# Audio tower: gated convolution mixer, causal attention, gated three-expert attention

A Trainium2 kernel in raw Bass, and a series of changes to it. Each change is traced through the code, then its result is given.

The kernel pipelines four batch items through stages M, A and F: a prologue, a first pass, a loop over `MID` and two closing passes each issue a fixed list of keys on every engine. The tensor engine writes matmuls and transposes into three PSUM ring tensors and `acc`, the scalar and Vector engines empty them, GpSimd does elementwise work and set-up constants, and the sync engine issues the loads, stores and relayouts through DRAM. `filled` and `emptied` counts, turned into per-item wait values by `Tally`, order the ring; further semaphores order the buffers in SBUF. Constants are written before or in the prologue: `made` and `consts` count GpSimd's memsets and selects, `zeroed` counts the Vector engine's constant memsets, and `w_in` and `w_all` count the weight loads.

## The inputs

The reference program's inputs, by name, type and shape:

~~~text
x: float32 [4, 750, 192]
L0_tok_W_in: float32 [384, 192]
L0_tok_conv_w: float32 [384, 1, 4]
L0_tok_conv_b: float32 [384]
L0_tok_W_x: float32 [384, 384]
L0_tok_W_z: float32 [384, 384]
L0_tok_W_out: float32 [192, 384]
L0_tok_gamma: float32 [192]
L0_tok_beta: float32 [192]
L0_attn_w_attn: float32 [576, 192]
L0_attn_b_attn: float32 [576]
L0_attn_w_proj: float32 [192, 192]
L0_attn_b_proj: float32 [192]
L0_ffn_Wqk: float32 [192, 384]
L0_ffn_bqk: float32 [384]
L0_ffn_Wv: float32 [3, 192, 64]
L0_ffn_bv: float32 [3, 64]
L0_ffn_conv_w: float32 [64, 1, 3]
L0_ffn_conv_b: float32 [64]
L0_ffn_glob: float32 [4, 64]
L0_ffn_pos_bias: float32 [64, 64]
L0_ffn_Wg1: float32 [192, 32]
L0_ffn_bg1: float32 [32]
L0_ffn_Wg2: float32 [32, 3]
L0_ffn_bg2: float32 [3]
L0_ffn_Wp: float32 [192, 192]
L0_ffn_bp: float32 [192]
~~~

## The kernel

This version passes the check below. Parts that the changes do not touch are left out, as marked.

~~~python
from contextlib import ExitStack
import concourse.bass as bass
from concourse import mybir
F32 = mybir.dt.float32
F32R = mybir.dt.float32r
BF16 = mybir.dt.bfloat16
ACT = mybir.ActivationFunctionType
ALU = mybir.AluOpType
AX = mybir.AxisListType
B, T, D = 4, 750, 192
DI = 2 * D
TAPS = 4
P, NT = 125, 6
KH, NK = 96, 2
MI = DI // 128
H, DH = 12, 16
HG, NG = 4, 3
E, HD, GH = 3, 64, 32
VS = 32
SPLIT = 500
C0 = 512 - SPLIT
RING = 3
NEG = -1.0e30
QPARTS = (0, 0, 0, 1, 1, 2)
KPARTS = (0, 1, 2, 0, 1, 0)
STACK = DH * len(QPARTS)
QRUNS = ((0, 3, 0, True), (3, 2, 1, True), (5, 1, 2, True))
KRUNS = ((0, 3, 0, False), (3, 2, 0, False), (5, 1, 0, False))
QK_ORDER = (0, NK, 1, NK + 1)
HT = H // NK
MPARTS = 2
LAG, END_LAG, TURN_LAG = 0, 1, 1
F_LEAD = 2
HOLD = 3
AHEAD = 5
M_HOLD = 2
TURN = 3
def cuts(a, z):
    return [(s, e) for s, e in ((a, min(z, SPLIT)), (max(a, SPLIT), z)) if s < e]
HEADS = {"s1": tuple(1024 // max(256, 1 << (P * (i + 1) - 1).bit_length()) for i in range(NT)),
         "s2": tuple(1024 // max(256, 1 << (P * (NT - i) - 1).bit_length()) for i in range(NT))}
def steps(st, kind, g):
    if st == "F":
        return [(st, kind, g, i, 0) for i in range(NT)]
    return [(st, kind, g, i, h) for i in range(NT) for h in range(0, HG, HEADS[kind][i])]
def heads_in_tiles(g):
    out = []
    for h in range(HG * g, HG * (g + 1)):
        if out and h // HT == out[-1][0]:
            out[-1][2] += 1
        else:
            out.append([h // HT, h % HT, 1, h - HG * g])
    return out
A_STEPS = len(steps("A", "s1", 0))
# ... lines 55 to 84 left out
GROUPS = [("A", 0), ("A", 1), ("F", 0), ("F", 1), ("F", 2), ("A", 2)]
SLOT = (0, 1, 1)
A1_AT, F_AT, A2_AT = A_STEPS, 2 * A_STEPS, 2 * A_STEPS + E * NT
EARLIEST = {("A", 1): lambda k: HOLD + k * (A_STEPS - HOLD - AHEAD) // A_STEPS,
# ... lines 89 to 123 left out
F_FROM, F_TO = 2, 38
M_FROM = 2
LD_AHEAD = 8
O_FROM = 6
# ... lines 128 to 154 left out
def checked(order):
    at = {k: n for n, k in enumerate(order)}
    assert at["A", "pv", NG - 1, NT - 1] < at["M", "v", 0]
    assert max(at[steps("A", "s2", 0)[-1]], at["M", "pw", 1]) < at["M", "ld", 0] < at["M", "s1", 0, 0, 0]
    assert at["A", "mt", NG - 1] < at["M", "s1", 0, 0, 0] and at["A", "s1", 2, 0, 0] > at["A", "ld", 2]
    if order is MID:
        assert max(at["F", "lo", 0, 2], at["F", "vg", NT // 2 - 1]) < at["M", "xt", 0]
        assert at["F", "g3"] < at["F", "yt", 0] and at["F", "lo", 0, 2] < at["F", "s1", 0, 0, 0]
    for st in "MAF":
        assert [k for k in order if k[0] == st] in ([], [k for k in MID if k[0] == st])
MID = order_of("MAF", F_TO)
PROLOGUE = [k for k in MID if k[0] == "M"]
FIRST = order_of("MA", M_FROM)
LAST = [k for k in MID if k[0] != "M"]
EPILOGUE = [k for k in MID if k[0] == "F"]
checked(MID)
checked(FIRST)
EMPTIER = {("M", n): "dve" for n in ("s1", "mt")}
# ... lines 173 to 178 left out
def in_ring(k):
    return k[:2] in EMPTIER
UNITS = {st: [k for k in MID if k[0] == st and in_ring(k)] for st in "MAF"}
FILL_AT = {k: n + 1 for ks in UNITS.values() for n, k in enumerate(ks)}
EMPTY_AT, EMPTY_PER = {}, {}
# ... lines 184 to 188 left out
SPLIT_AT = {n: c + 1 for c, n in enumerate(k[2] for k in MID if k[:2] == ("F", "hi"))}
class Tally:
    def __init__(self, sem, per, start=0):
        self.sem, self.per, self.start = sem, per, start
    def at(self, b, k):
        i, off = b
        return self.sem, i * self.per + (off * self.per + self.start + k)
class Pass:
    def __init__(self, order, i):
        self.order = order
        self.first = order is PROLOGUE
        self.b = {"M": (i, 2), "A": (i, 1), "F": (i, 0)}
        self.stages = {k[0] for k in order}
        self.groups = [g for g in GROUPS if g[0] in self.stages]
        self.products = [k for k in order if k[1] == "pv"]
        units = [k for k in order if in_ring(k)]
        self.slot = {k: n % RING for n, k in enumerate(units)}
        self.old = {k: units[n - RING] for n, k in enumerate(units) if n >= RING}
O_IN = 0
O_QK = O_IN + DI
O_V = O_QK + 2 * D
O_PROJ = O_V + D
O_FQK = O_PROJ + D
O_VG = O_FQK + 2 * D
O_WP = O_VG + D + GH
W96 = O_WP + D
O_X = 0
O_Z = O_X + DI
O_OUT = O_Z + DI
W128 = O_OUT + D
C_CONV = 0
C_QK = C_CONV + MI * (TAPS + 1)
C_FQK = C_QK + 2 * NK
C_FC = C_FQK + E
COLS = C_FC + 4
R_GAMMA = 0
R_BETA = R_GAMMA + D
R_BV = R_BETA + D
R_BPROJ = R_BV + D
R_BV2 = R_BPROJ + D
R_BG1 = R_BV2 + D
R_BP = R_BG1 + GH
R_WG2 = R_BP + D
R_BG2 = R_WG2 + E * GH
ROWS = R_BG2 + E
CONSTS = (-0.5, 0.5, -1.0, D / (D - 1.0), 1e-6, 1e-5)
N_CONSTS, N_MADE = 5, 4 + len(CONSTS)
NSTAT = 2 * NT + 1
def audio_tower(nc, x, w96, w128, cols, rows, out):
    with ExitStack() as ctx:
        def sb(name, shape, dt=F32):
            return ctx.enter_context(nc.sbuf_tensor(name, shape, dt))
        def sem(name):
            return ctx.enter_context(nc.semaphore(name))
        def tally(name, per, start=0):
            return Tally(sem(name), per, start)
        W = sb("W", [KH, NK, W96])
        W3 = sb("W3", [128, MI, W128])
        Cc = sb("Cc", [128, COLS])
        R = sb("R", [P, ROWS])
        idf = sb("idf", [128, 128])
        idb = sb("idb", [128, 128], BF16)
        mask_q = sb("mask_q", [P, P + 1], BF16)
        mask_k = sb("mask_k", [P, P + 1], BF16)
        expo = sb("expo", [P, len(CONSTS), NT])
        xin = sb("xin", [P, NT, D])
        stats = sb("stats", [P, 3, NT, 6])
# ... lines 256 to 262 left out
        h1 = sb("h1", [P, NT, D])
        qs = sb("qs", [STACK + MPARTS, 2, HG, T], BF16)
        ks = sb("ks", [STACK + MPARTS, 2, HG, T], BF16)
        va_ = sb("vaug", [P, NT, H, VS])
# ... lines 267 to 288 left out
        def over(tensors):
            with ExitStack() as stage:
                return [stage.enter_context(nc.sbuf_tensor(n, s, dt)) for n, s, dt in tensors]
# ... lines 292 to 302 left out
        stackd = nc.dram_tensor("stackd", [B, 2 * NK, len(QPARTS), KH, T], BF16, kind="Internal").ap()
        rowsd = nc.dram_tensor("rowsd", [NG, MPARTS * HG * NT, P], BF16, kind="Internal").ap()
        rowsf = nc.dram_tensor("rowsf", [E, 2 * NT, P], F32, kind="Internal").ap()
        ps = [ctx.enter_context(nc.psum_tensor(f"ps{n}", [128, 1024], F32)) for n in range(RING)]
        acc = ctx.enter_context(nc.psum_tensor("acc", [128, 1024], F32))
# ... lines 308 to 350 left out
        def ring(p, key):
            return ps[p.slot[key]]
        def filled_at(p, key):
            return filled[key[0]].at(p.b[key[0]], FILL_AT[key])
        def emptied_at(p, key):
            return emptied[key[0], EMPTIER[key[:2]]].at(p.b[key[0]], EMPTY_AT[key])
        def free_at(p, key):
            return emptied_at(p, p.old[key])
        def one(ap, b):
            i, off = b
            return ap[i + off:i + off + 1] if isinstance(i, int) else ap[off:][bass.ds(i, 1)]
        def passes(eng, run):
            run(Pass(PROLOGUE, -2), None)
            run(Pass(FIRST, -1), Pass(PROLOGUE, -2))
            with eng.Fori(0, B - 2) as i:
                run(Pass(MID, i), Pass(MID, i - 1))
            run(Pass(LAST, B - 2), Pass(MID, B - 3))
            run(Pass(EPILOGUE, B - 1), Pass(LAST, B - 2))
        M_END = ("M", "v", NT // 2 - 1)
        A_END = ("A", "p", NT // 2 - 1)
        F_END = ("F", "p2", NT // 2 - 1)
        @block.sync
        def _(sp):
            def run(p, before):
                for key in p.order:
                    st, what = key[:2]
                    b = p.b[st]
                    if key == ("M", "x"):
                        if before:
                            sp.wait_ge(*filled_at(before, ("M", "xt", NK - 1)))
                        if "F" in p.stages:
                            sp.wait_ge(*stored.at(p.b["F"], 0))
                        sp.dma_start(xin[:, :, :], one(x, b).rearrange("o (n p) d -> p (o n) d", p=P)
                                     ).then_inc(x_in.sem, 16)
                    elif what == "pw":
                        n = key[2]
                        tile = QK_ORDER[n]
                        sp.wait_ge(*split.at(b, 4 * (n + 1)))
                        for r, count, part, spread in QRUNS if tile < NK else KRUNS:
                            src = parts[:, n % 2, part:part + 1, :].to_broadcast([KH, count, T]) if spread \
                                else parts[:, n % 2, part:part + count, :]
                            sp.dma_start(one(stackd, b)[:, tile, r:r + count].rearrange("o r p t -> p (o r) t"), src
                                         ).then_inc(stack_w[n].sem, 16)
                    elif what == "ld":
                        g = key[2]
                        if "A" in p.stages:
                            sp.wait_ge(*filled_at(p, steps("A", "s2", {"M0": 0, "A2": 1, "M1": NG - 1}[f"{st}{g}"])[-1]))
                        if st == "M":
                            for n in ((0, 1), (2, 3))[g]:
                                sp.wait_ge(*stack_w[n].at(b, 48))
                        for side, dst in enumerate((qs, ks)):
                            for tile, h, count, to in heads_in_tiles(g):
                                sp.dma_start(dst[0:STACK, SLOT[g], to:to + count, :],
                                             one(stackd, b)[:, side * NK + tile].rearrange(
                                                 "o r (i h) t -> (o r i) h t", h=HT)[:, h:h + count, :]
                                             ).then_inc(stack_r[g].sem, 16)
                    elif what == "md":
                        g = key[2]
                        sp.wait_ge(*emptied_at(p, (st, "mt", g)))
                        if st != "F":
                            sp.dma_start(rowsd[g], mrow[:, :]).then_inc(mrow_w[g].sem, 16)
                            sp.wait_ge(*mrow_w[g].at(b, 16))
                            sp.dma_start(qs[STACK:STACK + MPARTS, SLOT[g], :, :],
                                         rowsd[g].rearrange("(a h t) c -> a h (t c)", a=MPARTS, h=HG)
                                         ).then_inc(mrows[g].sem, 16)
                        else:
                            sp.dma_start(rowsf[g], mfrow[:, :].bitcast(F32)).then_inc(mfrow_w[g].sem, 16)
                            sp.wait_ge(*mfrow_w[g].at(b, 16))
                            sp.dma_start(qb[HD:HD + 2, g, :].bitcast(F32), rowsf[g].rearrange("(a t) c -> a (t c)", a=2)
                                         ).then_inc(mfrows[g].sem, 16)
                    elif what == "st":
                        sp.wait_ge(*emptied_at(p, F_END))
                        sp.dma_start(one(out, b)[:, 0:P * (NT - 1), :].rearrange("o (n p) d -> p (o n) d", p=P),
                                     xin[:, 0:NT - 1, :]).then_inc(stored.sem, 16)
                        sp.dma_start(one(out, b)[:, P * (NT - 1):T - 1, :].rearrange("o (n p) d -> p (o n) d", p=P - 1),
                                     xin[0:P - 1, NT - 1:NT, :]).then_inc(stored.sem, 16)
                    if p.first and key == ("M", "x"):
                        sp.dma_start(W[:, :, 0:DI], w96[:, :, 0:DI]).then_inc(w_in, 16)
                        sp.dma_start(Cc[:, :], cols).then_inc(w_in, 16)
                        sp.dma_start(W3[:, :, :], w128).then_inc(w_all, 16)
                        sp.dma_start(R[:, :], rows).then_inc(w_all, 16)
                        sp.dma_start(W[:, :, DI:W96], w96[:, :, DI:W96]).then_inc(w_all, 16)
            passes(sp, run)
            sp.wait_ge(stored.sem, 32 * (B + 1))
        @block.tensor
        def _(pe):
            def turn(p, key, src):
                d = ring(p, key)
                for i in range(NT):
                    c = C0 + P * i
                    mm = nc.tensor.transpose(d[0:KH, c:c + P], src[:, i, :], idf[0:P, 0:P])
                return mm
            def by_feature(p, key, w, src, m):
                d = ring(p, key)
                n = len(w)
                for s, e in cuts(0, T):
                    for k in range(n):
                        mm = nc.tensor.matmul(d[0:m, C0 + s:C0 + e], w[k], src[k][:, s:e],
                                              start=(k == 0), stop=(k == n - 1))
                return mm
            def by_token(p, key, src, w, width):
                d = ring(p, key)
                n = len(w)
                for o in range(2):
                    i = 2 * key[2] + o
                    for k in range(n):
                        mm = nc.tensor.matmul(d[0:P, 512 * o:512 * o + width], src[k][:, P * i:P * (i + 1)], w[k],
                                              start=(k == 0), stop=(k == n - 1))
                return mm
# ... lines 460 to 498 left out
            def times_values(st, g, i):
                for s, e in cuts(P * i, T):
                    for h in range(HG if st == "A" else 1):
                        if st == "A":
                            w, m0, m1 = va_[:, i, HG * g + h, :], VS * h, VS * (h + 1)
                        else:
                            w, m0, m1 = v2[:, i, g, :], 0, HD + 1
                        mm = nc.tensor.matmul(acc[m0:m1, C0 + s:C0 + e], w, pt[:, i % 2, h, s:e],
                                              start=(i == 0), stop=(P * (i + 1) == e))
                return mm
            def result_turn(d, st, g):
                m = 128 if st == "A" else HD + 1
                for t in range(NT):
                    c = 512 * (t // 3) + 128 * (t % 3)
                    mm = nc.tensor.transpose(d[0:P, c:c + m], ysb[0:m, GROUPS.index((st, g)) % 2, P * t:P * (t + 1)],
                                             idf[0:m, 0:m])
                return mm
            def wk(o, n):
                return [W[:, k, o:o + n] for k in range(NK)]
            def tiles_of(t, n=NK):
                return [t[:, k, :] for k in range(n)]
            def run(p, before):
                if before:
                    pe.wait_ge(*emptied_at(before, M_END if "A" not in before.stages else A_END))
                for key in p.order:
                    st, what = key[:2]
                    b = p.b[st]
                    n = key[2] if len(key) > 2 else None
                    if in_ring(key) and key in p.old:
                        pe.wait_ge(*free_at(p, key))
                    if what == "xt":
                        pe.wait_ge(*x_in.at(b, 16))
                        mm = turn(p, key, xin[:, :, KH * n:KH * (n + 1)])
                    elif what == "xe":
                        if p.first:
                            pe.wait_ge(w_in, 32)
                        pe.wait_ge(*emptied_at(p, ("M", "xt", NK - 1)))
                        mm = by_feature(p, key, wk(O_IN + 128 * n, 128), tiles_of(xT), 128)
                    elif what in ("xg", "zg"):
                        if p.first:
                            pe.wait_ge(w_all, 48)
                        pe.wait_ge(*mixed.at(b, MI))
                        o = 128 * n + (O_X if what == "xg" else O_Z)
                        mm = by_feature(p, key, [W3[:, k, o:o + 128] for k in range(MI)], tiles_of(cv, MI), 128)
                    elif what == "y":
# ... lines 544 to 546 left out
                        pe.wait_ge(*normed[1].at(b, 1))
                        mm = turn(p, key, hn[:, :, KH * n:KH * (n + 1)])
                    elif what == "qk":
                        pe.wait_ge(*emptied_at(p, ("M", "nt", NK - 1)))
                        mm = by_feature(p, key, wk(O_QK + KH * QK_ORDER[n], KH), tiles_of(nT), KH)
                    elif what == "v":
                        mm = by_token(p, key, tiles_of(nT), wk(O_V, D), D)
                    elif what == "s1":
                        if key[3:] == (0, 0):
                            if p.first:
                                pe.wait_ge(consts, N_CONSTS)
                                pe.wait_ge(made, N_MADE)
                                pe.wait_ge(zeroed, 8)
                            if st != "F":
                                pe.wait_ge(*stack_r[n].at(b, stack_r[n].per))
                            else:
                                pe.wait_ge(*lo.at(b, SPLIT_AT[n]))
                        mm = maxima_scores(ring(p, key), *(key[:1] + key[2:]))
                    elif what == "mt":
                        if st != "F":
                            pe.wait_ge(*msplit.at(b, 2 * (n + 1)))
                            mm = nc.tensor.transpose(ring(p, key)[0:KH, C0:C0 + P], m3[:, n % 2, :], idf[0:P, 0:P])
                        else:
                            pe.wait_ge(*mfsplit.at(b, 2 * (n + 1)))
                            mm = nc.tensor.transpose(ring(p, key)[0:KH, C0:C0 + P], mf[:, n % 2, :], idf[0:P, 0:P])
                    elif what == "s2":
                        if key[3:] == (0, 0):
# ... lines 574 to 578 left out
                    elif what == "pv":
                        if key[3] == 0:
                            at = p.groups.index((st, n))
                            if at:
                                other, g = p.groups[at - 1]
                                pe.wait_ge(*y_out[other].at(p.b[other], g + 1))
                            if st == "A" and n == 0:
                                pe.wait_ge(*emptied[("M", "dve")].at(b, EMPTY_AT["M", "v", NT // 2 - 1]))
                            if st == "F" and n == 0:
                                pe.wait_ge(*emptied_at(p, ("F", "vg", NT // 2 - 1)))
                        pe.wait_ge(*emptied_at(p, [k for k in steps(st, "s2", n) if k[3] == key[3]][-1]))
# ... lines 590 to 606 left out
                        mm = by_token(p, key, tiles_of(nT2), wk(O_VG, D + GH), D + GH)
                    elif what == "o2":
                        pe.wait_ge(*emptied_at(p, ("F", "yt", E - 1)))
                        mm = turn(p, key, ynf[:, :, KH * n:KH * (n + 1)])
                    elif what == "p2":
                        pe.wait_ge(*emptied_at(p, ("F", "o2", NK - 1)))
                        mm = by_token(p, key, tiles_of(yT), wk(O_WP, D), D)
                    if in_ring(key):
                        mm.then_inc(filled[st].sem, 1)
            pe.wait_ge(consts, 1)
            passes(pe, run)
        @block.scalar
        def _(act):
            def run(p, before):
                def row(key, m=128):
                    return ring(p, key)[0:m, C0:C0 + T]
                for key in p.order:
                    st, what = key[:2]
                    b = p.b[st]
                    n = key[2] if len(key) > 2 else None
                    if in_ring(key) and EMPTIER[key[:2]] == "act":
                        act.wait_ge(*filled_at(p, key))
                    if what == "xt":
# ... lines 630 to 724 left out
                    if in_ring(key) and EMPTIER[key[:2]] == "act":
                        ins.then_inc(emptied[st, "act"].sem, 1)
            act.wait_ge(w_in, 32)
            passes(act, run)
        @block.vector
        def _(dve):
            def tiles(ap):
                return ap.unsqueeze(1).to_broadcast([P, NT, ap.shape[-1]])
            def moments(b, n, src):
                for t in range(NT):
                    nc.vector.bn_stats(stats[:, n, t, :], src[:, t, :]).then_inc(stat[n].sem, 1)
                dve.wait_ge(*stat[n].at(b, NT))
                nc.vector.memset(begun[:, n:n + 1], 0.0).then_inc(stat[n].sem, 1)
                for t in range(NT):
                    nc.vector.bn_aggr(mv[:, n, t, :], stats[:, n, t:t + 1, :]).then_inc(stat[n].sem, 1)
            def normalise(n, dst, src):
                for t in range(NT):
                    last = nc.vector.tensor_scalar(dst[:, t, :], src[:, t, :], mv[:, n, t, 0:1], rs[:, n, t:t + 1],
                                                   ALU.subtract, ALU.mult)
                last.then_inc(normed[n].sem, 1)
            def gate(b, part):
                def step(k, ins):
                    ins.then_inc(gate_v.sem, 1)
                    if k not in (4, 7, 16):
                        dve.wait_ge(*gate_v.at(b, k))
                def over(ap):
                    return ap.unsqueeze(2).to_broadcast([P, NT, E])
# ... lines 752 to 773 left out
                    step(9, nc.vector.tensor_tensor(z[:, 5, :, 0], q[2], q[1], ALU.is_le))
                    step(10, nc.vector.tensor_tensor(z[:, 4, :, 2], c[4], z[:, 5, :, 0], ALU.mult))
                    step(11, nc.vector.tensor_scalar(z[:, 6], z[:, 4], -1.0, 1.0, ALU.mult, ALU.add))
                    dve.wait_ge(*gate_a.at(b, 2))
                    step(12, nc.vector.tensor_tensor(z[:, 8], z[:, 3], z[:, 6], ALU.mult))
                    step(13, nc.vector.tensor_reduce(zs[:, 0], z[:, 8], AX.X, ALU.add))
                    step(14, nc.vector.reciprocal(zs[:, 1], zs[:, 0]))
                    step(15, nc.vector.tensor_tensor(z[:, 10], z[:, 8], over(zs[:, 1]), ALU.mult))
                    step(16, nc.vector.tensor_copy(z[:, 9, :, 0], zs[:, 0]))
            def constant_parts(k):
                if k == 0:
                    nc.vector.memset(m3[:, :, :], 0.0).then_inc(zeroed, 1)
                    nc.vector.memset(mf[:, :, :], 0.0).then_inc(zeroed, 1)
                elif k == 1:
                    nc.vector.memset(va_[:, :, :, :], 0.0).then_inc(zeroed, 1)
                elif k == 2:
                    nc.vector.memset(qb[HD:KH, :, :].bitcast(F32), 0.0).then_inc(zeroed, 1)
                elif k == 3:
                    nc.vector.memset(kb[HD:KH, :, :].bitcast(F32), 0.0).then_inc(zeroed, 1)
                elif k == 5:
                    dve.wait_ge(zeroed, 5)
                    nc.vector.memset(kb[HD:HD + 2, :, :].bitcast(F32), -1.0).then_inc(zeroed, 1)
                    nc.vector.memset(va_[:, :, :, DH:DH + 1], 1.0).then_inc(zeroed, 1)
                    nc.vector.memset(v2[:, :, :, HD:HD + 1], 1.0).then_inc(zeroed, 1)
            def run(p, before):
                def pair(key, w):
                    return ring(p, key)[0:P, :].rearrange("p (o c) -> p o c", o=2)[:, :, 0:w]
                for key in p.order:
                    st, what = key[:2]
                    b = p.b[st]
                    n = key[2] if len(key) > 2 else None
                    if p.first and what in ("xg", "zg"):
                        constant_parts(2 * n + (what == "zg"))
                    if in_ring(key) and EMPTIER[key[:2]] == "dve":
                        dve.wait_ge(*filled_at(p, key))
                    if what == "pad":
                        dve.wait_ge(*emptied_at(p, ("M", "xt", NK - 1)))
                        nc.vector.memset(xe[:, :, 0:1], 0.0)
                        nc.vector.memset(xe[:, :, T + 1:T + TAPS - 1], 0.0).then_inc(padded.sem, 1)
                    elif st == "M" and what == "cv":
                        if key[3] == 0:
                            dve.wait_ge(*emptied_at(p, ("M", "xe", n)))
# ... lines 816 to 818 left out
                        if k == 0:
                            nc.vector.tensor_scalar(cv[:, n, :], xe[:, n, 0:T], Cc[:, w:w + 1],
                                                    Cc[:, w + TAPS:w + TAPS + 1], ALU.mult, ALU.add
                                                    ).then_inc(tap.sem, 1)
                        else:
                            dve.wait_ge(*tap.at(b, TAPS * n + k))
                            nc.vector.scalar_tensor_tensor(cv[:, n, :], xe[:, n, k:k + T], Cc[:, w + k:w + k + 1],
                                                           cv[:, n, :], ALU.mult, ALU.add).then_inc(tap.sem, 1)
                    elif what == "h":
                        dve.wait_ge(*tanhs.at(b, n + 1))
                        nc.vector.scalar_tensor_tensor(cv[:, n, :], tg[:, n % 2, :], 1.0, cv[:, n, :],
                                                       ALU.add, ALU.mult).then_inc(mixed.sem, 1)
                    elif what in ("xg", "zg"):
                        o = what == "zg"
                        dve.wait_ge(*tanhs.at(b, MI + 2 * n + o + 1))
                        if o and n >= 2:
                            dve.wait_ge(*gated.at(b, n - 1))
                        ins = nc.vector.scalar_tensor_tensor(sg[:, n % 2, :] if o else gT[:, n, 0:T], tg[:, o, :], 1.0,
                                                             ring(p, key)[:, C0:C0 + T], ALU.add, ALU.mult)
                    elif what == "m0":
                        if p.first:
                            dve.wait_ge(w_all, 48)
                            dve.wait_ge(zeroed, 8)
                        dve.wait_ge(*emptied_at(p, ("M", "y", NT // 2 - 1)))
                        moments(b, 0, y)
                    elif what == "n0":
                        dve.wait_ge(*stat[0].at(b, NSTAT))
                        for t in range(NT):
                            last = nc.vector.scalar_tensor_tensor(t1[:, t, :], y[:, t, :], mv[:, 0, t, 0:1],
                                                                  R[:, R_GAMMA:R_GAMMA + D], ALU.subtract, ALU.mult)
                        last.then_inc(affine.sem, 1)
                        dve.wait_ge(*var[0].at(b, 4))
# ... lines 851 to 860 left out
                    elif what == "n1":
                        dve.wait_ge(*var[1].at(b, 2))
                        normalise(1, hn, h0)
                    elif what == "sp":
                        k = key[3]
                        whole, part, rest = f[:, n % 2, :], parts[:, n % 2], fr[:, :]
# ... lines 867 to 989 left out
                    elif what == "p2":
# ... lines 991 to 996 left out
                        ins = nc.vector.tensor_tensor(xin[:, 2 * n:2 * n + 2, :], pair(key, D), h1[:, 2 * n:2 * n + 2, :],
                                                      ALU.add)
                    if in_ring(key) and EMPTIER[key[:2]] == "dve":
                        ins.then_inc(emptied[st, "dve"].sem, 1)
                    if what == "s1" and st != "F" and key == steps(st, "s1", n)[-1]:
                        dve.wait_ge(*emptied_at(p, key))
                        c = HG * NT
                        nc.vector.tensor_copy(mb[:, :], m3[:, n % 2, 0:c]).then_inc(msplit.sem, 1)
                        dve.wait_ge(*msplit.at(b, 2 * n + 1))
                        nc.vector.tensor_tensor(m3[:, n % 2, c:2 * c], m3[:, n % 2, 0:c], mb[:, :], ALU.subtract
                                                ).then_inc(msplit.sem, 1)
                    elif what == "s1" and st == "F" and key[3] == NT - 1:
                        dve.wait_ge(*emptied_at(p, key))
                        nc.vector.tensor_copy(mfr[:, :], mf[:, n % 2, 0:NT]).then_inc(mfsplit.sem, 1)
                        dve.wait_ge(*mfsplit.at(b, 2 * n + 1))
                        nc.vector.tensor_tensor(mf[:, n % 2, NT:2 * NT], mf[:, n % 2, 0:NT], mfr[:, :], ALU.subtract
                                                ).then_inc(mfsplit.sem, 1)
            nc.vector.memset(begun[:, :], 0.0).then_inc(stored.sem, 32)
            dve.wait_ge(w_in, 32)
            passes(dve, run)
        @block.gpsimd
        def _(pool):
            def select(dst, base, step, channel, fill, op=ALU.is_ge):
                nc.gpsimd.affine_select(out=dst, in_=dst, compare_op=op, fill=fill, base=base,
                                        pattern=[[step, dst.shape[-1]]], channel_multiplier=channel
                                        ).then_inc(consts, 1)
            def tiles(ap):
                return ap.unsqueeze(1).to_broadcast([P, NT, ap.shape[-1]])
            def run(p, before):
                for key in p.order:
                    st, what = key[:2]
                    b = p.b[st]
                    if what == "b0":
                        if "A" in before.stages:
                            pool.wait_ge(*emptied_at(before, A_END))
                        pool.wait_ge(*affine.at(b, 2))
                        nc.gpsimd.tensor_tensor(h0b[:, :, :], h0[:, :, :], tiles(R[:, R_BPROJ:R_BPROJ + D]), ALU.add
                                                ).then_inc(h0b_ok.sem, 1)
                    elif what == "g":
                        n = key[2]
                        pool.wait_ge(*emptied_at(p, ("M", "zg", n)))
                        nc.gpsimd.tensor_tensor(gT[:, n, 0:T], gT[:, n, 0:T], sg[:, n % 2, :], ALU.mult
                                                ).then_inc(gated.sem, 1)
                    elif what == "r0":
                        pool.wait_ge(*stat[0].at(b, NSTAT))
                        nc.gpsimd.tensor_tensor(va[:, 0, :], mv[:, 0, :, 1], expo[:, 3, :], ALU.mult
                                                ).then_inc(var[0].sem, 1)
                        pool.wait_ge(*var[0].at(b, 1))
                        nc.gpsimd.tensor_tensor(sd[:, :], va[:, 0, :], expo[:, 1, :], ALU.pow).then_inc(var[0].sem, 1)
                        pool.wait_ge(*var[0].at(b, 2))
                        nc.gpsimd.tensor_tensor(sde[:, :], sd[:, :], expo[:, 4, :], ALU.add).then_inc(var[0].sem, 1)
                        pool.wait_ge(*var[0].at(b, 3))
                        nc.gpsimd.tensor_tensor(rs[:, 0, :], sde[:, :], expo[:, 2, :], ALU.pow).then_inc(var[0].sem, 1)
                    elif what in ("r1", "rs"):
                        n = 1 if what == "r1" else 2
                        pool.wait_ge(*stat[n].at(b, NSTAT))
                        nc.gpsimd.tensor_tensor(va[:, n, :], mv[:, n, :, 1], expo[:, 5, :], ALU.add
                                                ).then_inc(var[n].sem, 1)
                        pool.wait_ge(*var[n].at(b, 1))
                        nc.gpsimd.tensor_tensor(rs[:, n, :], va[:, n, :], expo[:, 0, :], ALU.pow
                                                ).then_inc(var[n].sem, 1)
                    elif what == "bo":
                        pool.wait_ge(*normed[2].at(b, 1))
                        nc.gpsimd.tensor_tensor(h1[:, :, :], h1[:, :, :], tiles(R[:, R_BP:R_BP + D]), ALU.add
                                                ).then_inc(h1b_ok.sem, 1)
                    elif what == "gp":
                        pool.wait_ge(*relu.at(b, 1))
                        for e in range(E):
                            nc.gpsimd.tensor_tensor(gm[:, e], gt[:, 1], tiles(R[:, R_WG2 + GH * e:R_WG2 + GH * (e + 1)]),
                                                    ALU.mult).then_inc(gate_p.sem, 1)
            nc.gpsimd.memset(idf[:, :], 0.0).then_inc(made, 1)
            pool.wait_ge(made, 1)
            select(idf[:, :], 0, -1, 1, 1.0, ALU.not_equal)
            for t in (idb, mask_q, mask_k):
                nc.gpsimd.memset(t[:, :], 0.0).then_inc(made, 1)
            for n, v in enumerate(CONSTS):
                nc.gpsimd.memset(expo[:, n, :], v).then_inc(made, 1)
            pool.wait_ge(made, N_MADE)
            select(idb[:, :], 0, -1, 1, 1.0, ALU.not_equal)
            select(mask_q[:, :], 0, -1, 1, NEG)
            select(mask_k[:, :], -1, 1, -1, NEG)
            pool.wait_ge(consts, N_CONSTS - 1)
            nc.gpsimd.memset(ks[STACK:STACK + MPARTS, :, :, :], -1.0).then_inc(consts, 1)
            pool.wait_ge(consts, N_CONSTS)
            passes(pool, run)
def kernel(x, **w):
    import numpy as np
    import concourse.bacc as bacc
    from concourse.bass_utils import run_bass_kernel_spmd
    w = {k[3:]: np.asarray(v) for k, v in w.items()}
    x = np.ascontiguousarray(x)
    def contract(mats, n, p):
        a = np.concatenate(mats, axis=1)
        return np.ascontiguousarray(a.reshape(n, p, -1).transpose(1, 0, 2))
    wqk, bqk = w["ffn_Wqk"], w["ffn_bqk"]
    both = [wqk[:, HD * n:HD * (n + 1)] for e in range(E) for n in (e, E + e)]
    qk = np.arange(2 * D).reshape(2 * NK, HT, DH).transpose(0, 2, 1).reshape(-1)
    w96 = contract([w["tok_W_in"].T, w["attn_w_attn"][qk].T, w["attn_w_attn"][2 * D:].T, w["attn_w_proj"].T, *both,
                    *w["ffn_Wv"], w["ffn_Wg1"], w["ffn_Wp"]], NK, KH)
    w128 = contract([w["tok_W_x"].T, w["tok_W_z"].T, w["tok_W_out"].T], MI, 128)
    cols = np.zeros((128, COLS), np.float32)
    conv = np.concatenate([w["tok_conv_w"][:, 0, :], w["tok_conv_b"][:, None]], axis=1)
    cols[:, C_CONV:C_QK] = conv.reshape(MI, 128, TAPS + 1).transpose(1, 0, 2).reshape(128, -1)
    cols[:KH, C_QK:C_FQK] = w["attn_b_attn"][qk].reshape(2 * NK, KH).T
    cols[:, C_FQK:C_FC] = bqk.reshape(2, E, HD).transpose(0, 2, 1).reshape(128, E)
    cols[:HD, C_FC:C_FC + 3] = w["ffn_conv_w"][:, 0, :]
    cols[:HD, C_FC + 3] = w["ffn_conv_b"]
    row = np.concatenate([w["tok_gamma"], w["tok_beta"], w["attn_b_attn"][2 * D:], w["attn_b_proj"],
                          w["ffn_bv"].reshape(-1), w["ffn_bg1"], w["ffn_bp"],
                          w["ffn_Wg2"].T.reshape(-1), w["ffn_bg2"]])
    rows = np.ascontiguousarray(np.broadcast_to(row, (P, ROWS)))
    nc = bacc.Bacc("TRN2", target_bir_lowering=False, num_devices=1)
    arrays = {"x_dram": x, "w96_dram": w96, "w128_dram": w128, "cols_dram": cols, "rows_dram": rows}
    aps = [nc.dram_tensor(n, a.shape, mybir.dt.from_np(a.dtype), kind="ExternalInput").ap()
           for n, a in arrays.items()]
    out = nc.dram_tensor("out_dram", (B, T - 1, D), F32, kind="ExternalOutput").ap()
    audio_tower(nc, *aps, out)
    r = run_bass_kernel_spmd(nc, [arrays], core_ids=[0])
    return r.results[0]["out_dram"]
~~~

## The check

Each version is built for the chip and then run in the instruction-level simulator with its race detector on. The run must end, and the outputs must be finite and agree with the reference within bounds. A version can fail by a data race (a PSUM bank conflict among them), a semaphore race, a deadlock, NaN or inf, wrong values, a read of memory that it has not written, or a refusal by the build. The simulator fills memory that was never written with NaN and refuses most reads of bytes that still belong to an earlier tile.

## Change 1, to the kernel above

~~~diff
--- before.py
+++ after.py
@@ -1077,7 +1077,6 @@
             select(mask_k[:, :], -1, 1, -1, NEG)
             pool.wait_ge(consts, N_CONSTS - 1)
             nc.gpsimd.memset(ks[STACK:STACK + MPARTS, :, :, :], -1.0).then_inc(consts, 1)
-            pool.wait_ge(consts, N_CONSTS)
             passes(pool, run)
 def kernel(x, **w):
     import numpy as np
~~~

The change removes GpSimd's wait for `consts` to reach `N_CONSTS`, which stood between its last set-up memset and `passes(pool, run)`. Two things are to be checked: whether every reader of `ks`, `idb`, `mask_q` and `mask_k` waits on `consts` itself, and whether the GpSimd instructions in `run` use only buffers whose set-up writes an earlier wait covers.

The selects on `idf`, `idb`, `mask_q` and `mask_k` post `consts` four times, and the memset of `ks[STACK:STACK + MPARTS]` posts the fifth. Before the prologue's first `s1` the tensor engine runs `pe.wait_ge(consts, N_CONSTS)` with `N_CONSTS` 5, so its readers wait for all five themselves. That place holds without the deleted line.

In `run`, GpSimd starts with `g` on `gT` and `sg`, and `expo` is covered by `pool.wait_ge(made, N_MADE)`; by buffer nothing is missing. By core it is different. The cores take an instruction's partitions in sixteens, counted from the partition at which it starts. The memset starts at partition `STACK` = 96, so its two partitions fall to core 0. `g` covers 128 partitions from 0, so core 6 writes 96 to 111. The Trainium skill's "GPSIMD Engine Reference" says that a core starts the next instruction once its own share is done and that nothing but an instruction's own implementation synchronises the cores.

`g` waits only for `emptied_at(p, ("M", "zg", n))`, and the work behind that needs `consts` at 1. Core 6 may therefore write its slice while core 0 still writes partitions 96 and 97, which is a race.

Verdict: it fails with a data race.

Result: the version failed with a data race.

~~~text
RaceCondition: Serialization hazard (Pool instruction with Q7 core 0 writing SBUF partitions 96-111 then Pool instruction with Q7 core 6 writing SBUF partitions 96-111): the earlier instruction is Pool instruction #20 and engine Pool is only synchronized with Pool instructions through #19 when the current instruction issues; two Q7 cores both reading, or both writing, the same 16 SBUF partitions at the same time can corrupt data and hang the Pool engine (seen on trn2 hardware). Make the Pool engine wait for the earlier instruction's completion before it issues the current one.
Earlier instruction:
I-7180 :  PL Memset wait:S[consts]>=4 out=[dt.bfloat16@ks_set+576000:[[6000, 2], [1, 6000]]] mode=Const constant=49024  update:S[consts]++1
Current instruction:
[cut]
~~~

## Change 2, to the kernel above

~~~diff
--- before.py
+++ after.py
@@ -232,7 +232,7 @@
 R_BG2 = R_WG2 + E * GH
 ROWS = R_BG2 + E
 CONSTS = (-0.5, 0.5, -1.0, D / (D - 1.0), 1e-6, 1e-5)
-N_CONSTS, N_MADE = 5, 4 + len(CONSTS)
+N_CONSTS, N_MADE = 4, 4 + len(CONSTS)
 NSTAT = 2 * NT + 1
 def audio_tower(nc, x, w96, w128, cols, rows, out):
     with ExitStack() as ctx:
@@ -556,7 +556,7 @@
                             if p.first:
                                 pe.wait_ge(consts, N_CONSTS)
                                 pe.wait_ge(made, N_MADE)
-                                pe.wait_ge(zeroed, 8)
+                                pe.wait_ge(zeroed, 9)
                             if st != "F":
                                 pe.wait_ge(*stack_r[n].at(b, stack_r[n].per))
                             else:
@@ -780,21 +780,6 @@
                     step(14, nc.vector.reciprocal(zs[:, 1], zs[:, 0]))
                     step(15, nc.vector.tensor_tensor(z[:, 10], z[:, 8], over(zs[:, 1]), ALU.mult))
                     step(16, nc.vector.tensor_copy(z[:, 9, :, 0], zs[:, 0]))
-            def constant_parts(k):
-                if k == 0:
-                    nc.vector.memset(m3[:, :, :], 0.0).then_inc(zeroed, 1)
-                    nc.vector.memset(mf[:, :, :], 0.0).then_inc(zeroed, 1)
-                elif k == 1:
-                    nc.vector.memset(va_[:, :, :, :], 0.0).then_inc(zeroed, 1)
-                elif k == 2:
-                    nc.vector.memset(qb[HD:KH, :, :].bitcast(F32), 0.0).then_inc(zeroed, 1)
-                elif k == 3:
-                    nc.vector.memset(kb[HD:KH, :, :].bitcast(F32), 0.0).then_inc(zeroed, 1)
-                elif k == 5:
-                    dve.wait_ge(zeroed, 5)
-                    nc.vector.memset(kb[HD:HD + 2, :, :].bitcast(F32), -1.0).then_inc(zeroed, 1)
-                    nc.vector.memset(va_[:, :, :, DH:DH + 1], 1.0).then_inc(zeroed, 1)
-                    nc.vector.memset(v2[:, :, :, HD:HD + 1], 1.0).then_inc(zeroed, 1)
             def run(p, before):
                 def pair(key, w):
                     return ring(p, key)[0:P, :].rearrange("p (o c) -> p o c", o=2)[:, :, 0:w]
@@ -802,8 +787,6 @@
                     st, what = key[:2]
                     b = p.b[st]
                     n = key[2] if len(key) > 2 else None
-                    if p.first and what in ("xg", "zg"):
-                        constant_parts(2 * n + (what == "zg"))
                     if in_ring(key) and EMPTIER[key[:2]] == "dve":
                         dve.wait_ge(*filled_at(p, key))
                     if what == "pad":
@@ -838,7 +821,7 @@
                     elif what == "m0":
                         if p.first:
                             dve.wait_ge(w_all, 48)
-                            dve.wait_ge(zeroed, 8)
+                            dve.wait_ge(zeroed, 9)
                         dve.wait_ge(*emptied_at(p, ("M", "y", NT // 2 - 1)))
                         moments(b, 0, y)
                     elif what == "n0":
@@ -1012,6 +995,16 @@
                         nc.vector.tensor_tensor(mf[:, n % 2, NT:2 * NT], mf[:, n % 2, 0:NT], mfr[:, :], ALU.subtract
                                                 ).then_inc(mfsplit.sem, 1)
             nc.vector.memset(begun[:, :], 0.0).then_inc(stored.sem, 32)
+            nc.vector.memset(m3[:, :, :], 0.0).then_inc(zeroed, 1)
+            nc.vector.memset(mf[:, :, :], 0.0).then_inc(zeroed, 1)
+            nc.vector.memset(va_[:, :, :, :], 0.0).then_inc(zeroed, 1)
+            nc.vector.memset(qb[HD:KH, :, :].bitcast(F32), 0.0).then_inc(zeroed, 1)
+            nc.vector.memset(kb[HD:KH, :, :].bitcast(F32), 0.0).then_inc(zeroed, 1)
+            dve.wait_ge(zeroed, 5)
+            nc.vector.memset(ks[STACK:STACK + MPARTS, :, :, :], -1.0).then_inc(zeroed, 1)
+            nc.vector.memset(kb[HD:HD + 2, :, :].bitcast(F32), -1.0).then_inc(zeroed, 1)
+            nc.vector.memset(va_[:, :, :, DH:DH + 1], 1.0).then_inc(zeroed, 1)
+            nc.vector.memset(v2[:, :, :, HD:HD + 1], 1.0).then_inc(zeroed, 1)
             dve.wait_ge(w_in, 32)
             passes(dve, run)
         @block.gpsimd
@@ -1075,9 +1068,6 @@
             select(idb[:, :], 0, -1, 1, 1.0, ALU.not_equal)
             select(mask_q[:, :], 0, -1, 1, NEG)
             select(mask_k[:, :], -1, 1, -1, NEG)
-            pool.wait_ge(consts, N_CONSTS - 1)
-            nc.gpsimd.memset(ks[STACK:STACK + MPARTS, :, :, :], -1.0).then_inc(consts, 1)
-            pool.wait_ge(consts, N_CONSTS)
             passes(pool, run)
 def kernel(x, **w):
     import numpy as np
~~~

The change moves the memsets of `constant_parts` ahead of the Vector engine's passes, moves the `ks` memset there from GpSimd, and adjusts the counts of `consts` and `zeroed`. Two things are to be checked: whether every reader of `ks`, `idb` and the masks waits for a count that covers their writes, and whether the overlapping memsets of `kb` and `va_` stay ordered.

GpSimd now posts `consts` four times, for `idf`, `idb`, `mask_q` and `mask_k`, and `N_CONSTS` is 4. `made` still gets four memsets and six of `expo`, 10 in all. The Vector engine posts `zeroed` for five zero fills and then for `ks`, `kb`, `va_` and `v2`, nine in all. Before the prologue's first `s1` the tensor engine waits for 4, 10 and 9, so each count needs every write behind it. Partitions 96 and 97 of `ks` have one writer; the `ld` loads write rows 0 to 95.

The zero fill of `va_` is the third increment and that of `kb[HD:KH]` the fifth. `dve.wait_ge(zeroed, 5)` stands before the fills of `kb[HD:HD + 2]` and `va_[:, :, :, DH:DH + 1]`, and no later memset has been issued there, so 5 means exactly those five.

GpSimd may enter `passes` with its last selects still open. Those selects and every operand in `run` start at partition 0, so each Q7 core keeps its own sixteen partitions and takes its shares in turn.

Verdict: it passes the check.

Result: the version passed the check.

## Change 3, to the kernel above

~~~diff
--- before.py
+++ after.py
@@ -231,8 +231,8 @@
 R_WG2 = R_BP + D
 R_BG2 = R_WG2 + E * GH
 ROWS = R_BG2 + E
+N_CONSTS = 4
 CONSTS = (-0.5, 0.5, -1.0, D / (D - 1.0), 1e-6, 1e-5)
-N_CONSTS, N_MADE = 5, 4 + len(CONSTS)
 NSTAT = 2 * NT + 1
 def audio_tower(nc, x, w96, w128, cols, rows, out):
     with ExitStack() as ctx:
@@ -371,6 +371,8 @@
         F_END = ("F", "p2", NT // 2 - 1)
         @block.sync
         def _(sp):
+            sp.dma_start(W[:, :, 0:DI], w96[:, :, 0:DI]).then_inc(w_in, 16)
+            sp.dma_start(Cc[:, :], cols).then_inc(w_in, 16)
             def run(p, before):
                 for key in p.order:
                     st, what = key[:2]
@@ -425,8 +427,6 @@
                         sp.dma_start(one(out, b)[:, P * (NT - 1):T - 1, :].rearrange("o (n p) d -> p (o n) d", p=P - 1),
                                      xin[0:P - 1, NT - 1:NT, :]).then_inc(stored.sem, 16)
                     if p.first and key == ("M", "x"):
-                        sp.dma_start(W[:, :, 0:DI], w96[:, :, 0:DI]).then_inc(w_in, 16)
-                        sp.dma_start(Cc[:, :], cols).then_inc(w_in, 16)
                         sp.dma_start(W3[:, :, :], w128).then_inc(w_all, 16)
                         sp.dma_start(R[:, :], rows).then_inc(w_all, 16)
                         sp.dma_start(W[:, :, DI:W96], w96[:, :, DI:W96]).then_inc(w_all, 16)
@@ -530,8 +530,6 @@
                         pe.wait_ge(*x_in.at(b, 16))
                         mm = turn(p, key, xin[:, :, KH * n:KH * (n + 1)])
                     elif what == "xe":
-                        if p.first:
-                            pe.wait_ge(w_in, 32)
                         pe.wait_ge(*emptied_at(p, ("M", "xt", NK - 1)))
                         mm = by_feature(p, key, wk(O_IN + 128 * n, 128), tiles_of(xT), 128)
                     elif what in ("xg", "zg"):
@@ -553,10 +551,6 @@
                         mm = by_token(p, key, tiles_of(nT), wk(O_V, D), D)
                     elif what == "s1":
                         if key[3:] == (0, 0):
-                            if p.first:
-                                pe.wait_ge(consts, N_CONSTS)
-                                pe.wait_ge(made, N_MADE)
-                                pe.wait_ge(zeroed, 8)
                             if st != "F":
                                 pe.wait_ge(*stack_r[n].at(b, stack_r[n].per))
                             else:
@@ -613,7 +607,9 @@
                         mm = by_token(p, key, tiles_of(yT), wk(O_WP, D), D)
                     if in_ring(key):
                         mm.then_inc(filled[st].sem, 1)
-            pe.wait_ge(consts, 1)
+            pe.wait_ge(consts, N_CONSTS)
+            pe.wait_ge(zeroed, 6)
+            pe.wait_ge(w_in, 32)
             passes(pe, run)
         @block.scalar
         def _(act):
@@ -790,11 +786,13 @@
                     nc.vector.memset(qb[HD:KH, :, :].bitcast(F32), 0.0).then_inc(zeroed, 1)
                 elif k == 3:
                     nc.vector.memset(kb[HD:KH, :, :].bitcast(F32), 0.0).then_inc(zeroed, 1)
-                elif k == 5:
+                elif k == 4:
                     dve.wait_ge(zeroed, 5)
                     nc.vector.memset(kb[HD:HD + 2, :, :].bitcast(F32), -1.0).then_inc(zeroed, 1)
                     nc.vector.memset(va_[:, :, :, DH:DH + 1], 1.0).then_inc(zeroed, 1)
                     nc.vector.memset(v2[:, :, :, HD:HD + 1], 1.0).then_inc(zeroed, 1)
+                else:
+                    nc.vector.memset(ks[STACK:STACK + MPARTS, :, :, :], -1.0).then_inc(zeroed, 1)
             def run(p, before):
                 def pair(key, w):
                     return ring(p, key)[0:P, :].rearrange("p (o c) -> p o c", o=2)[:, :, 0:w]
@@ -836,9 +834,6 @@
                         ins = nc.vector.scalar_tensor_tensor(sg[:, n % 2, :] if o else gT[:, n, 0:T], tg[:, o, :], 1.0,
                                                              ring(p, key)[:, C0:C0 + T], ALU.add, ALU.mult)
                     elif what == "m0":
-                        if p.first:
-                            dve.wait_ge(w_all, 48)
-                            dve.wait_ge(zeroed, 8)
                         dve.wait_ge(*emptied_at(p, ("M", "y", NT // 2 - 1)))
                         moments(b, 0, y)
                     elif what == "n0":
@@ -1012,7 +1007,16 @@
                         nc.vector.tensor_tensor(mf[:, n % 2, NT:2 * NT], mf[:, n % 2, 0:NT], mfr[:, :], ALU.subtract
                                                 ).then_inc(mfsplit.sem, 1)
             nc.vector.memset(begun[:, :], 0.0).then_inc(stored.sem, 32)
+            nc.vector.memset(m3[:, :, :], 0.0).then_inc(zeroed, 1)
+            nc.vector.memset(mf[:, :, :], 0.0).then_inc(zeroed, 1)
+            nc.vector.memset(va_[:, :, :, :], 0.0).then_inc(zeroed, 1)
+            nc.vector.memset(qb[HD:KH, :, :].bitcast(F32), 0.0).then_inc(zeroed, 1)
+            dve.wait_ge(zeroed, 4)
+            nc.vector.memset(va_[:, :, :, DH:DH + 1], 1.0).then_inc(zeroed, 1)
+            nc.vector.memset(v2[:, :, :, HD:HD + 1], 1.0).then_inc(zeroed, 1)
             dve.wait_ge(w_in, 32)
+            dve.wait_ge(w_all, 48)
+            dve.wait_ge(zeroed, 6)
             passes(dve, run)
         @block.gpsimd
         def _(pool):
@@ -1064,20 +1068,22 @@
                         for e in range(E):
                             nc.gpsimd.tensor_tensor(gm[:, e], gt[:, 1], tiles(R[:, R_WG2 + GH * e:R_WG2 + GH * (e + 1)]),
                                                     ALU.mult).then_inc(gate_p.sem, 1)
-            nc.gpsimd.memset(idf[:, :], 0.0).then_inc(made, 1)
-            pool.wait_ge(made, 1)
-            select(idf[:, :], 0, -1, 1, 1.0, ALU.not_equal)
-            for t in (idb, mask_q, mask_k):
+            for t in (idf, idb, mask_q, mask_k):
                 nc.gpsimd.memset(t[:, :], 0.0).then_inc(made, 1)
             for n, v in enumerate(CONSTS):
                 nc.gpsimd.memset(expo[:, n, :], v).then_inc(made, 1)
-            pool.wait_ge(made, N_MADE)
+            n = 4 + len(CONSTS)
+            pool.wait_ge(made, n)
+            nc.gpsimd.memset(kb[HD:KH, :, :].bitcast(F32), 0.0).then_inc(made, 1)
+            pool.wait_ge(made, n + 1)
+            nc.gpsimd.memset(ks[STACK:STACK + MPARTS, :, :, :], -1.0).then_inc(made, 1)
+            pool.wait_ge(made, n + 2)
+            nc.gpsimd.memset(kb[HD:HD + 2, :, :].bitcast(F32), -1.0).then_inc(made, 1)
+            pool.wait_ge(made, n + 3)
+            select(idf[:, :], 0, -1, 1, 1.0, ALU.not_equal)
             select(idb[:, :], 0, -1, 1, 1.0, ALU.not_equal)
             select(mask_q[:, :], 0, -1, 1, NEG)
             select(mask_k[:, :], -1, 1, -1, NEG)
-            pool.wait_ge(consts, N_CONSTS - 1)
-            nc.gpsimd.memset(ks[STACK:STACK + MPARTS, :, :, :], -1.0).then_inc(consts, 1)
-            pool.wait_ge(consts, N_CONSTS)
             passes(pool, run)
 def kernel(x, **w):
     import numpy as np
~~~

The change moves the first loads and most waits for constants to the engines' starts, issues most constant memsets there as well, and keeps `constant_parts`, extended, in the prologue. Two things are to be checked: whether `dve.wait_ge(zeroed, 5)` in `constant_parts` still waits for the memsets issued there before it, and whether the tensor engine's reads of `ks` and `kb` follow the last writes to their constant rows.

Ahead of its passes the Vector engine posts `zeroed` for `m3`, `mf`, `va_` and `qb`, then for `va_` and `v2`, and waits for 6. `constant_parts` then adds 2, 1 and 1 for k = 0 to 2, so the zero fill of `kb[HD:KH]` at k = 3 is the eleventh increment. At k = 4 `dve.wait_ge(zeroed, 5)` has been met since the start and waits for nothing. The next line writes -1.0 into `kb[HD:HD + 2]`, inside the zero fill's rows. The Trainium skill's "VectorE: DVE Perf Modes" says that the flush between two Vector ops is no data-visibility fence, so no awaited count orders these two writes. `va_` at k = 1 and k = 4 lost that wait too, whatever else may order its fills; `kb` stands first in the branch.

The tensor engine's `pe.wait_ge(zeroed, 6)` predates the prologue's fills of `kb` and of `ks` at k = 5. Its reads still follow them, since it waits on `normed[1]`, which the Vector queue posts behind them. The fault is the pair of `kb` writes, a data race on one engine.

Verdict: it fails with a data race.

Result: the version failed with a data race.

~~~text
RaceCondition: Single-core race (core 0)
WRITE(kb) without proper synchronization with prior op WRITE(kb) which is DVE instruction #32, but this WRITE is only synchronized with DVE instructions through #29.
Prior Instruction I-5376 : DVE Memset out=[dt.float32@kb_set+144000:[[2250, 32], [1, 2250]]] mode=Const constant=0  update:S[zeroed]++1
Current Instruction I-5381 : DVE Memset wait:S[zeroed]>=5 out=[dt.float32@kb_set+144000:[[2250, 2], [1, 2250]]] mode=Const constant=3212836864  update:S[zeroed]++1
~~~

## Change 4, on top of change 2

~~~diff
--- before.py
+++ after.py
@@ -553,10 +553,6 @@
                         mm = by_token(p, key, tiles_of(nT), wk(O_V, D), D)
                     elif what == "s1":
                         if key[3:] == (0, 0):
-                            if p.first:
-                                pe.wait_ge(consts, N_CONSTS)
-                                pe.wait_ge(made, N_MADE)
-                                pe.wait_ge(zeroed, 9)
                             if st != "F":
                                 pe.wait_ge(*stack_r[n].at(b, stack_r[n].per))
                             else:
@@ -780,6 +776,17 @@
                     step(14, nc.vector.reciprocal(zs[:, 1], zs[:, 0]))
                     step(15, nc.vector.tensor_tensor(z[:, 10], z[:, 8], over(zs[:, 1]), ALU.mult))
                     step(16, nc.vector.tensor_copy(z[:, 9, :, 0], zs[:, 0]))
+            def constant_parts():
+                nc.vector.memset(m3[:, :, :], 0.0).then_inc(zeroed, 1)
+                nc.vector.memset(mf[:, :, :], 0.0).then_inc(zeroed, 1)
+                nc.vector.memset(va_[:, :, :, :], 0.0).then_inc(zeroed, 1)
+                nc.vector.memset(qb[HD:KH, :, :].bitcast(F32), 0.0).then_inc(zeroed, 1)
+                nc.vector.memset(kb[HD:KH, :, :].bitcast(F32), 0.0).then_inc(zeroed, 1)
+                dve.wait_ge(zeroed, 5)
+                nc.vector.memset(ks[STACK:STACK + MPARTS, :, :, :], -1.0).then_inc(zeroed, 1)
+                nc.vector.memset(kb[HD:HD + 2, :, :].bitcast(F32), -1.0).then_inc(zeroed, 1)
+                nc.vector.memset(va_[:, :, :, DH:DH + 1], 1.0).then_inc(zeroed, 1)
+                nc.vector.memset(v2[:, :, :, HD:HD + 1], 1.0).then_inc(zeroed, 1)
             def run(p, before):
                 def pair(key, w):
                     return ring(p, key)[0:P, :].rearrange("p (o c) -> p o c", o=2)[:, :, 0:w]
@@ -787,6 +794,8 @@
                     st, what = key[:2]
                     b = p.b[st]
                     n = key[2] if len(key) > 2 else None
+                    if p.first and key == ("M", "xg", 0):
+                        constant_parts()
                     if in_ring(key) and EMPTIER[key[:2]] == "dve":
                         dve.wait_ge(*filled_at(p, key))
                     if what == "pad":
@@ -995,16 +1004,6 @@
                         nc.vector.tensor_tensor(mf[:, n % 2, NT:2 * NT], mf[:, n % 2, 0:NT], mfr[:, :], ALU.subtract
                                                 ).then_inc(mfsplit.sem, 1)
             nc.vector.memset(begun[:, :], 0.0).then_inc(stored.sem, 32)
-            nc.vector.memset(m3[:, :, :], 0.0).then_inc(zeroed, 1)
-            nc.vector.memset(mf[:, :, :], 0.0).then_inc(zeroed, 1)
-            nc.vector.memset(va_[:, :, :, :], 0.0).then_inc(zeroed, 1)
-            nc.vector.memset(qb[HD:KH, :, :].bitcast(F32), 0.0).then_inc(zeroed, 1)
-            nc.vector.memset(kb[HD:KH, :, :].bitcast(F32), 0.0).then_inc(zeroed, 1)
-            dve.wait_ge(zeroed, 5)
-            nc.vector.memset(ks[STACK:STACK + MPARTS, :, :, :], -1.0).then_inc(zeroed, 1)
-            nc.vector.memset(kb[HD:HD + 2, :, :].bitcast(F32), -1.0).then_inc(zeroed, 1)
-            nc.vector.memset(va_[:, :, :, DH:DH + 1], 1.0).then_inc(zeroed, 1)
-            nc.vector.memset(v2[:, :, :, HD:HD + 1], 1.0).then_inc(zeroed, 1)
             dve.wait_ge(w_in, 32)
             passes(dve, run)
         @block.gpsimd
~~~

The change moves the Vector engine's constant memsets into the prologue at `("M", "xg", 0)` and removes the tensor engine's waits on `consts`, `made` and `zeroed` before `s1`. Two things are to be checked: whether other semaphores order the tensor engine's reads after the Vector memsets, and whether they order its reads of `idb`, `mask_q` and `mask_k` after GpSimd's selects.

`constant_parts()` runs on the Vector engine at `("M", "xg", 0)` of the prologue and posts `zeroed` nine times; `m0` still waits for 9. Further on, `n1` runs `normalise(1, hn, h0)`, whose last instruction posts `normed[1]`. The Vector queue is strictly first in, first out, so that increment follows the nine fills. The tensor engine runs `pe.wait_ge(*normed[1].at(b, 1))` before it transposes `hn`. Those transposes feed `qk`, and `qk` feeds the loads that `s1` awaits on `stack_r`. The tensor engine's `s1` and all that follows it come after the fills.

GpSimd issues its selects before `passes(pool, run)`. `n1` first waits for `var[1].at(b, 2)`, and GpSimd's `r1` in `run` posts that count. The selects and `r1` all start at partition 0, so each Q7 core finishes its share of the selects before its share of `r1`, which completes only when all cores are done. The chain `r1`, `n1`, `normed[1]`, `hn` puts `idb`, `mask_q` and `mask_k` before the first `s1`. The earlier use of `idf` keeps `pe.wait_ge(consts, 1)`.

Verdict: it passes the check.

Result: the version passed the check.

## Change 5, to the kernel above

~~~diff
--- before.py
+++ after.py
@@ -556,7 +556,7 @@
                             if p.first:
                                 pe.wait_ge(consts, N_CONSTS)
                                 pe.wait_ge(made, N_MADE)
-                                pe.wait_ge(zeroed, 8)
+                                pe.wait_ge(zeroed, 9)
                             if st != "F":
                                 pe.wait_ge(*stack_r[n].at(b, stack_r[n].per))
                             else:
~~~

The change raises the count of `zeroed` for which the tensor engine waits before its first `s1` from 8 to 9. Two things are to be checked: whether the increments of `zeroed` in `constant_parts`, over all the values of `k` it is called with, add up to the awaited count, and whether all of them can occur before the tensor engine passes that wait.

`constant_parts` is called only under `p.first`, with k = `2 * n + (what == "zg")`; `MI` is 3, so k takes 0 to 5 once each. k = 0 posts `zeroed` twice, k = 1, 2 and 3 once each, k = 4 matches no branch, and k = 5 posts three times. That is 2 + 3 + 3 = 8. The tensor engine now asks for 9.

All eight do arrive: on the Vector engine `m0` waits for 8, which its own earlier memsets have posted, and goes on. At `("M", "s1", 0, 0, 0)` the tensor engine then stops at `pe.wait_ge(zeroed, 9)` with the count at 8. By `EMPTIER` the Vector engine empties that unit, so it stops in `dve.wait_ge(*filled_at(p, key))`, for an increment that the tensor engine posts only after the scores.

No call of `constant_parts` is left, because later passes are not `first`. The tensor engine waits for a ninth increment that no memset carries, and the Vector engine waits for the tensor engine. Neither can move, and the work behind them stops too: a deadlock.

Verdict: it deadlocks.

Result: the version deadlocked.

~~~text
DeadlockException: Deadlock detected!
simulate(): machine quiescent with 29 timeline(s) still parked — deadlock:
  core 0 I-4234: parked on SemWait { wait: SyncWait { sync_type: semaphore, id: 106, ant_name: Some("filled_A"), wait_mode: sem_ge_imm, wait_value: Some(1), wait_reg: None }, receive_overhead_ns: 8 }
  core 0 I-4236: parked on DeviceAcquire { device: Engine { engine: Activation, component: WAIT_STAGE }, role: OTHER, parts: DeviceParts { mask: 65535, mode: 0 } }
  core 0 I-4238: parked on DeviceAcquire { device: Engine { engine: Activation, component: WAIT_STAGE }, role: OTHER, parts: DeviceParts { mask: 65535, mode: 0 } }
  core 0 I-4242: parked on DeviceAcquire { device: Engine { engine: Activation, component: WAIT_STAGE }, role: OTHER, parts: DeviceParts { mask: 65535, mode: 0 } }
[cut]
~~~

## Change 6, on top of change 2

~~~diff
--- before.py
+++ after.py
@@ -530,8 +530,6 @@
                         pe.wait_ge(*x_in.at(b, 16))
                         mm = turn(p, key, xin[:, :, KH * n:KH * (n + 1)])
                     elif what == "xe":
-                        if p.first:
-                            pe.wait_ge(w_in, 32)
                         pe.wait_ge(*emptied_at(p, ("M", "xt", NK - 1)))
                         mm = by_feature(p, key, wk(O_IN + 128 * n, 128), tiles_of(xT), 128)
                     elif what in ("xg", "zg"):
~~~

The change removes the tensor engine's wait for 32 on `w_in` before the prologue's `xe` matmuls. Two things are to be checked: whether the wait on `emptied_at(p, ("M", "xt", NK - 1))` implies that the load of `W[:, :, 0:DI]` has landed, and whether the tensor engine's later reads of `W[:, :, DI:W96]` are still covered by its wait on `w_all`.

The loads of `W[:, :, 0:DI]` and `Cc` post 16 each on `w_in`, and no other load posts there, so 32 needs both complete. The scalar engine runs `act.wait_ge(w_in, 32)` ahead of `passes(act, run)`, and the branch `if what == "xt":` that empties the transposed input stands in its block. The tensor engine's wait on `emptied_at(p, ("M", "xt", NK - 1))` therefore counts an instruction issued behind that wait. The `xe` matmuls read `wk(O_IN + 128 * n, 128)`, which for n = 0 to 2 is columns 0 to 383, and `DI` is 384. They read only what has landed.

`w_all` gets 16 each for `W3`, `R` and `W[:, :, DI:W96]`. Under `p.first` the tensor engine waits for 48 at `xg` and `zg`. Every other offset into `W`, from `O_QK` on, is 384 or more, and its first user is `qk`, which reads `nT`, made from the mixer's result. Those matmuls stand behind `xg` in the tensor engine's program, where matmuls start in order, so the wait for 48 still covers them.

Verdict: it passes the check.

Result: the version passed the check.
